# A change to a kernel

A Trainium2 kernel in raw Bass. Each change is traced through the code before it is run; then its result is given, and at the end why.

## The inputs

From the reference program:

~~~python
kernel_name = 'mk_prb_d1_jaxref_r8_2a11e2'
_drawn_inputs = setup_inputs
def setup_inputs(seed: int=0):
    np.random.seed(seed)
    _w = jnp.asarray
    def _L0_attn_setup():
        import jax, jax.numpy as jnp
        import numpy as np
        NUM_HEADS = 16
        def _rope_tables(seq_len, head_dim, dtype):
            pos = jnp.arange(seq_len, dtype=jnp.float32)
            inv = jnp.power(10000.0, -2.0 * jnp.arange(head_dim // 2, dtype=jnp.float32) / head_dim)
            ang = pos[:, None] * inv[None, :]
            cos = jnp.repeat(jnp.cos(ang), 2, axis=-1).astype(dtype)
            sin = jnp.repeat(jnp.sin(ang), 2, axis=-1).astype(dtype)
            return (cos[None, None], sin[None, None])
        def _rotate_half_interleaved(x):
            x2 = jnp.stack([-x[..., 1::2], x[..., ::2]], axis=-1)
            return x2.reshape(x.shape)
        key = jax.random.key(seed)
        k0, k1, k2, k3 = jax.random.split(key, 4)
        B, N, C = (2, 256, 128)
        s = 1.0 / np.sqrt(C)
        return {'x': jax.random.normal(k0, (B, N, C), dtype=jnp.float32), 'Wq': jax.random.normal(k1, (C, C), dtype=jnp.float32) * s, 'Wk': jax.random.normal(k2, (C, C), dtype=jnp.float32) * s, 'Wv': jax.random.normal(k3, (C, C), dtype=jnp.float32) * s}
    _L0_attn_in = _L0_attn_setup()
    def _L0_ffn_setup():
        import jax, jax.numpy as jnp
        import numpy as np
        B, S, E, H, NE, TOP_K = (4, 256, 128, 256, 8, 2)
        key = jax.random.key(seed)
        ks = jax.random.split(key, 5)
        s = 0.02
        return {'x': jax.random.normal(ks[0], (B, S, E), jnp.float32), 'w1': jax.random.normal(ks[1], (NE, E, H), jnp.float32) * s, 'b1': jnp.zeros((NE, H), jnp.float32), 'w2': jax.random.normal(ks[2], (NE, H, H), jnp.float32) * s, 'b2': jnp.zeros((NE, H), jnp.float32), 'w3': jax.random.normal(ks[3], (NE, H, E), jnp.float32) * s, 'b3': jnp.zeros((NE, E), jnp.float32), 'gate_w': jax.random.normal(ks[4], (E, NE), jnp.float32) * s, 'gate_b': jnp.zeros((NE,), jnp.float32)}
    _L0_ffn_in = _L0_ffn_setup()
    _d = {'L0_attn_x': _L0_attn_in['x'], 'L0_attn_Wq': _L0_attn_in['Wq'], 'L0_attn_Wk': _L0_attn_in['Wk'], 'L0_attn_Wv': _L0_attn_in['Wv'], 'L0_ffn_w1': _L0_ffn_in['w1'], 'L0_ffn_b1': _L0_ffn_in['b1'], 'L0_ffn_w2': _L0_ffn_in['w2'], 'L0_ffn_b2': _L0_ffn_in['b2'], 'L0_ffn_w3': _L0_ffn_in['w3'], 'L0_ffn_b3': _L0_ffn_in['b3'], 'L0_ffn_gate_w': _L0_ffn_in['gate_w'], 'L0_ffn_gate_b': _L0_ffn_in['gate_b']}
    _x0 = _d['L0_attn_x']
    _d['L0_attn_x'] = jax.random.normal(jax.random.fold_in(jax.random.key(seed), 1), (4, 1024, 128), dtype=_x0.dtype)
    del _x0
    return _d
def setup_inputs(seed=0):
    import zlib
    import numpy as np
    out = dict(_drawn_inputs(seed))
    spreads = {'L0_ffn_b1': (0.0, 0.8),
     'L0_ffn_b2': (0.0, 0.8),
     'L0_ffn_b3': (0.0, 0.333),
     'L0_ffn_gate_b': (0.0, 0.47)}
    factors = {'L0_ffn_w1': 8.0, 'L0_ffn_w2': 8.0, 'L0_ffn_w3': 8.0, 'L0_ffn_gate_w': 2.893}
    for name, (base, spread) in spreads.items():
        noise = np.random.default_rng([zlib.crc32(name.encode()), seed]).standard_normal(out[name].shape)
        drawn = base * np.exp(spread * noise) if base else spread * noise
        out[name] = jnp.asarray(drawn.astype(out[name].dtype))
    for name, factor in factors.items():
        out[name] = (out[name] * factor).astype(out[name].dtype)
    return out
~~~

## The kernel

This version passes the check below. Parts that the changes do not touch are left out, as marked.

~~~python
import concourse.bass as bass
from concourse import mybir
from contextlib import ExitStack
F32 = mybir.dt.float32
F32R = mybir.dt.float32r
I32 = mybir.dt.int32
U32 = mybir.dt.uint32
ACT = mybir.ActivationFunctionType
ALU = mybir.AluOpType
AX = mybir.AxisListType
P = 128
B, N, C = 4, 1024, 128
H, D = 16, 8
HG = 4
G = H // HG
STEPS = B * G
TILES = B * N // P
BT = N // P
HALF = N // 2
MT = N // P
SCALE = float(D) ** -0.5
EPS = 1e-5
E_, HID = 8, 256
ST = 256
# ... lines 25 to 30 left out
SPLIT = 8
SAFE_SCORE = 60.0
def build(nc, x, Wq, Wk, Wv, w1, b1, w2, b2, w3, b3, gw, gb, rope_cos, rope_sin, consts, out):
    ctx = ExitStack()
    with ctx:
# ... lines 36 to 45 left out
        x_all = sb("x_all", [P, TILES, C])
        xn_all = sb("xn_all", [P, TILES, C])
        v_all = sb("v_all", [P, STEPS, MT, HG * D])
        attn_all = sb("attn_all", [P, STEPS, BT, HG * D])
        cst = sb("cst", [P, 3 * P + 8 + 40 + 32 + H])
        ident, before, ones = cst[:, 0:P], cst[:, P:2 * P], cst[:, 2 * P:3 * P]
        prefer = cst[:, 384:392]
        iota_tile = cst[:, 392:432]
        iota_fill = cst[:, 432:464]
        head_of = cst[:, 464:480]
        k_st = sb("k_st", [P, N], F32R)
        q_mv = sb("q_mv", [P, HG, N], F32R)
        v_st = sb("v_st", [P, MT, HG, 32])
# ... lines 59 to 61 left out
        logits = sb("logits", [P, TILES, E_])
        gates = sb("gates", [P, TILES, 2])
        slot_i = sb("slot_i", [P, 2, TILES], I32)
        expert_i = sb("expert_i", [P, 40], I32)
# ... lines 66 to 75 left out
        xnT = pr[:, 3072:4096]
# ... lines 77 to 80 left out
        wT = sb("wT", [P, 5, C])
        part_hi = sb("part_hi", [P, 2, HALF], F32R)
        part_lo = sb("part_lo", [P, 2, HALF], F32R)
        stats = sb("stats", [P, TILES, 6])
# ... lines 85 to 91 left out
        flag_i = sb("flag_i", [1, 1], I32)
        row_max = sb("row_max", [P, MT, HG])
        shift_hi = sb("shift_hi", [P, MT, HG], F32R)
        shift_nt = sb("shift_nt", [P, 2 * MT, 2, HG])
        shift_rows = sb("shift_rows", [P, P])
        rt = sb("rt", [P, 12, TILES, E_])
        rs = sb("rs", [P, 8, TILES])
        rcmp = sb("rcmp", [P, 40, E_])
        r8 = sb("r8", [P, 4, E_])
        w1_sb = sb("w1_sb", [P, 2, HID])
        w2_sb = sb("w2_sb", [P, 2, 2, HID])
        w3_sb = sb("w3_sb", [P, 2, 2, C])
        xs_sb = sb("xs_sb", [P, 2, 2, C])
        xsT = sb("xsT", [P, 2, ST])
# ... lines 106 to 109 left out
        def bank(k, n=1):
            return ps[:, 512 * k:512 * (k + n)]
        trans_ps, v_ps = bank(0, 2), bank(6, 2)
# ... lines 113 to 125 stand in the diff
            l1_done l2_done l3_done g1_done g2_done y_made y_stored0 y_stored1
            squares_made norms_done norms_read bound_made bound_summed flag_made shift_zeroed mx_loaded mx_scores mx_read mx_made mx_turned mx_copied mx_stored
            gathered combined comb_chain out_ready out_stored attn_ended experts_ended""".split()
        S = {n: sem(n) for n in names}
# ... lines 130 to 136 left out
        def _(sp):
# ... lines 138 to 141 left out
            sp.dma_start(x_all[:, 0:BT, :], xv[:, 0]).then_inc(S["x_loaded0"], 16)
            for k, w in enumerate((Wq, Wk, Wv)):
                sp.dma_start(w_raw[:, k * C:(k + 1) * C], w).then_inc(S["small_loaded"], 16)
# ... lines 145 to 148 left out
            for b in range(1, B):
                sp.dma_start(x_all[:, b * BT:(b + 1) * BT, :], xv[:, b]).then_inc(S[f"x_loaded{b}"], 16)
# ... lines 151 to 162 left out
            with sp.Fori(0, B) as b:
                sp.wait_ge(S["xnb_made"], b * 1 + 1)
                sp.dma_start(xn_all[:, bass.ds(b * BT, BT), :], xnb).then_inc(S["xnb_saved"], 16)
# ... lines 166 to 171 left out
            for u in range(2):
                sp.wait_ge(parts_stored[u], 32 + 16 * 4 * B)
            def load_k(t, part, signal):
                cols = slice(part * HALF, (part + 1) * HALF)
                for strip, src in enumerate((khi_d, klo_d, khi_d)):
                    sp.dma_start(k_st[32 * strip:32 * strip + 32, cols].bitcast(F32),
                                 src[bass.ds(t * 32, 32), cols]).then_inc(signal, 16)
            def load_q(t, half, signal):
                cols = slice(half * HALF, (half + 1) * HALF)
                for strip, src in enumerate((qhi_d, qhi_d, qlo_d)):
                    for h in range(HG):
                        r = 32 * strip + D * h
                        sp.dma_start(q_mv[r:r + D, h, cols].bitcast(F32),
                                     src[bass.ds(t * 32 + D * h, D), cols]).then_inc(signal, 16)
            def load_shift(t, half, signal):
# ... lines 187 to 193 stand in the diff
                with sp.Fori(0, STEPS) as t:
                    sp.wait_ge(S["mx_scores"], t * (HG * MT) + 1)
# ... lines 196 to 198 left out
                sp.wait_ge(S["mx_stored"], 16 * MT * (STEPS + 1))
# ... lines 200 to 217 left out
            sp.wait_ge(S["x_scattered"], 16 * 2 * TILES)
            sp.wait_ge(S["routed"], 2)
            def load_tile(j, par, first):
                e = sp.value_load(expert_i[0:1, bass.ds(j, 1)], min_val=0, max_val=E_ - 1)
                if not first:
# ... lines 223 to 232 stand in the diff
                sp.dma_start(w3_sb[:, par], w3[bass.ds(e, 1)].rearrange("a (k p) n -> p (a k) n", p=P)).then_inc(w3_in[par], 16)
            load_tile(0, 0, True)
            load_tile(1, 1, True)
            with sp.Fori(0, (SLOT_TILES - 1) // 2) as i:
                load_tile(i * 2 + 2, 0, False)
# ... lines 238 to 251 stand in the diff
                    pool.wait_ge(S["hi_made"], b * 4 + (n + 1))
                    pool.wait_ge(parts_stored[u], b * 64 + 32 * (m + 1))
                    nc.gpsimd.tensor_tensor(part_lo[:, u, :], rot[:, u, :], part_hi[:, u, :].bitcast(F32),
                                            ALU.subtract).then_inc(S["lo_made"], 1)
            pool.wait_ge(S["x_zeroed"], 16 * (SLOT_ROOM // 4))
            pool.wait_ge(S["xnb_saved"], 16 + 16 * B)
            pool.wait_ge(S["routed"], 2)
            for i in range(TILES):
                for c in range(2):
                    nc.gpsimd.indirect_dma_start(
                        out=slots_x_d, out_offset=bass.IndirectOffsetOnAxis(ap=slot_i[:, c, i:i + 1].bitcast(U32), axis=0),
                        in_=xn_all[:, i, :], in_offset=None).then_inc(S["x_scattered"], 16)
            def store_y(j, par):
                pool.wait_ge(S["y_made"], j + 3)
                pool.dma_start(slots_y_d[bass.ds(j * ST, ST), :].rearrange("(k p) c -> p k c", p=P),
                               y_sb[:, par]).then_inc(y_stored[par], 16)
# ... lines 268 to 283 left out
        def _(act):
            act.sem_inc(S["v_copied"], 1)
            act.sem_inc(S["squares_made"], 2)
# ... lines 287 to 293 stand in the diff
                    ins = nc.scalar.activation(xnb[:, k, :], x_all[:, bass.ds(b * BT + k, 1), :].rearrange("p a c -> p (a c)"),
# ... lines 295 to 305 stand in the diff
                    act.wait_ge(parts_stored[u], b * 64 + 32 * (m + 1))
# ... lines 307 to 312 stand in the diff
            act.wait_ge(S["max_made"], 1)
            nc.scalar.activation(rt[:, 1], rt[:, 0], ACT.Exp).then_inc(S["exp_made"], 1)
            with act.If(act.value_load(flag_i[0:1, 0:1], min_val=0, max_val=1)):
                with act.Fori(0, STEPS) as t:
                    act.wait_ge(S["mx_copied"], t + 1)
                    for nt in range(MT):
                        act.dma_start(shift_d[bass.ds(t, 1), :, :, nt * P:(nt + 1) * P].rearrange("t a h n -> (t a h) n"),
                                      shift_rows[nt * 2 * HG:(nt + 1) * 2 * HG, :]).then_inc(S["mx_stored"], 16)
# ... lines 321 to 329 left out
            with act.Fori(0, SPLIT) as t:
                attention_exps(t)
# ... lines 332 to 341 stand in the diff
            gelus(0, 0)
            with act.Fori(0, (SLOT_TILES - 1) // 2) as i:
# ... lines 344 to 348 left out
        def _(dve):
            links = {}
            def link(ins, chain="dve_chain", base=None):
                links[chain] = links.get(chain, 0) + 1
                ins.then_inc(S[chain], 1)
                dve.wait_ge(S[chain], links[chain] if base is None else base + links[chain])
            dve.sem_inc(S["proj_read"], 2)
            dve.sem_inc(S["mx_read"], 2)
            dve.sem_inc(S["norms_read"], 1)
# ... lines 358 to 369 stand in the diff
            link(nc.vector.tensor_tensor(std[:, 1, :], stats[:, :, 1], stats[:, :, 4], ALU.subtract))
            link(nc.vector.scalar_tensor_tensor(std[:, 2, :], std[:, 1, :], 0.25, std[:, 1, :], ALU.mult, ALU.mult))
            link(nc.vector.tensor_tensor(std[:, 3, :], stats[:, :, 2], stats[:, :, 5], ALU.add))
            link(nc.vector.scalar_tensor_tensor(std[:, 0, :], std[:, 3, :], 1.0 / C, std[:, 2, :], ALU.mult, ALU.add))
            nc.vector.tensor_scalar(std[:, 1, :], std[:, 0, :], EPS, None, ALU.add).then_inc(S["stats_made"], 1)
            dve.wait_ge(S["wT_made"], 1)
            for k in range(3):
                src = v_ps[:, k * C:(k + 1) * C]
# ... lines 378 to 386 left out
            link(nc.vector.tensor_tensor(std[:, 3, :], std[:, 1, :], std[:, 2, :], ALU.mult))
            link(nc.vector.tensor_tensor(std[:, 2, :], std[:, 3, :], std[:, 0, :], ALU.add))
            link(nc.vector.tensor_scalar(std[:, 3, :], std[:, 2, :], 0.5, None, ALU.mult))
# ... lines 390 to 400 stand in the diff
                nc.vector.tensor_reduce(peak[:, n % 2, bass.ds(b * 2 + n // 2, 1)], trans_ps[0:H, HALF:N], AX.X, ALU.max)\
                    .then_inc(S["norms_read"], 1)
            with dve.Fori(0, B) as b:
                dve.wait_ge(S["trans_done"], b * 2 + 3)
                nc.vector.tensor_copy(xnT[:, 0:HALF], trans_ps[:, 0:HALF]).then_inc(S["xnT_made_v"], 1)
                for n in range(4):
# ... lines 407 to 410 left out
                    ins = nc.vector.tensor_tensor(t_sin, proj_ps[u][:, HALF:N], sin_sb[:, cols], ALU.mult)
                    ins.then_inc(S["proj_read"], 1)
                    dve.wait_ge(S["proj_read"], b * 4 + (n + 3))
                    dve.wait_ge(S["lo_made"], b * 4 + (n + 1))
# ... lines 415 to 428 stand in the diff
            dve.wait_ge(S["bound_summed"], 1)
# ... lines 430 to 483 stand in the diff
                        for nt in range(MT):
                            n = h * MT + nt
                            dve.wait_ge(S["mx_scores"], t * (HG * MT) + (n + 2))
                            nc.vector.tensor_reduce(row_max[:, nt, h:h + 1], score_ps[n % 2], AX.X, ALU.max, negate=True)\
                                .then_inc(S["mx_read"], 1)
                    dve.wait_ge(S["mx_read"], t * (HG * MT) + (HG * MT + 2))
                    nc.vector.tensor_copy(shift_hi[:], row_max[:]).then_inc(S["mx_made"], 1)
                    dve.wait_ge(S["mx_made"], t * 3 + 1)
                    nc.vector.tensor_copy(shift_nt[:, 0:MT, 0, :], shift_hi[:].bitcast(F32)).then_inc(S["mx_made"], 1)
                    nc.vector.tensor_tensor(shift_nt[:, 0:MT, 1, :], row_max[:], shift_hi[:].bitcast(F32), ALU.subtract).then_inc(S["mx_made"], 1)
                    dve.wait_ge(S["mx_turned"], t + 1)
                    dve.wait_ge(S["mx_stored"], t * (16 * MT) + 16 * MT)
                    nc.vector.tensor_copy(shift_rows[:], score_ps[2][:, 0:P]).then_inc(S["mx_copied"], 1)
            dve.wait_ge(S["v_copied"], B + 1)
# ... lines 498 to 505 left out
            def copy_o(t, half):
                dve.wait_ge(S["pv_done"], t * BLOCKS + (BLOCKS + (half + 1) * MT))
                nc.vector.tensor_copy(o_sb[:, half, :], o_ps[half]).then_inc(S["o_copied"], 1)
            def normalise(t, half):
                dve.wait_ge(S["o_turned"], t * 2 + (half + 1))
                o = o_ps[half].rearrange("p (k h d) -> p (k h) d", h=HG, d=32)
                nc.vector.reciprocal(o_rec[:], o[:, :, D:D + 1].rearrange("p a b -> p (a b)")).then_inc(S["norm_chain"], 1)
                dve.wait_ge(S["norm_chain"], t * 2 + (half + 1))
                nc.vector.tensor_tensor(attn_all[:, bass.ds(t, 1), 4 * half:4 * half + 4, :].rearrange("p a k (h d) -> p (a k h) d", d=D),
                                        o[:, :, 0:D], o_rec[:].rearrange("p (a b) -> p a b", b=1).to_broadcast([P, 4 * HG, D]),
                                        ALU.mult).then_inc(S["o_free"], 1)
                dve.wait_ge(S["o_free"], t * 2 + (half + 3))
            def combine(i):
                dve.wait_ge(S["gathered"], i * 128 + 128)
                for c in range(2):
                    for k in range(4):
                        xt = x_all[:, bass.ds(i * 4 + k, 1), :].rearrange("p a c -> p (a c)")
                        ins = nc.vector.scalar_tensor_tensor(xt, gath[:, 4 * c + k, :],
                                                             gates[:, bass.ds(i * 4 + k, 1), c], xt, ALU.mult, ALU.add)
# ... lines 525 to 530 stand in the diff
                if experts:
                    combine(t - SPLIT)
                if not last:
                    load_v(t + 1, 0)
                copy_o(t, 1)
# ... lines 536 to 541 stand in the diff
                dve.wait_ge(S["xs_turned"], j + 1)
                nc.vector.tensor_copy(xsT[:, par, :], xs_ps[par][:, 0:ST]).then_inc(S["xsT_made"], 1)
            def finish_y(j, par, first=False):
                e = dve.value_load(expert_i[0:1, bass.ds(j, 1)], min_val=0, max_val=E_ - 1)
                dve.wait_ge(S["l3_done"], j + 1)
                if not first:
                    dve.wait_ge(y_stored[par], (j - par) * 8)
                nc.vector.tensor_tensor(y_sb[:, par], y_ps[par][:, 0:2 * C].rearrange("p (k c) -> p k c", c=C),
                                        b3_sb[:, bass.ds(e, 1), :].to_broadcast([P, 2, C]), ALU.add).then_inc(S["y_made"], 1)
# ... lines 551 to 573 stand in the diff
            pe.sem_inc(S["trans_done"], 2)
            pe.sem_inc(S["mx_scores"], 1)
# ... lines 576 to 583 left out
            def norms(b, n):
                pe.wait_ge(S["squares_made"], b * 4 + (n + 3))
                pe.wait_ge(S["norms_read"], b * 4 + (n + 1))
                nc.tensor.matmul(trans_ps[0:H, HALF:N], head_r[:], squares[:, n % 2, :], start=True, stop=True)\
                    .then_inc(S["norms_done"], 1)
            with pe.Fori(0, B) as b:
                pe.wait_ge(S["norms_read"], b * 4 + 1)
                pe.wait_ge(S["xnb_made"], b * 1 + 1)
                pe.wait_ge(S["gate_copied"], b + 1)
                for k in range(BT):
                    ins = nc.tensor.transpose(trans_ps[:, k * C:(k + 1) * C], xnb[:, k, :], ident)
                    if k % 4 == 3:
# ... lines 596 to 605 stand in the diff
                    for s in range(2):
# ... lines 607 to 626 stand in the diff
                    pe.wait_ge(S["ka_loaded"], t * (16 * QK_LOADS) + 16 * QK_LOADS)
                    pe.wait_ge(S["q0_loaded"], t * (16 * Q_LOADS) + 16 * Q_LOADS)
                if j == 4:
                    pe.wait_ge(S["kb_loaded"], t * (16 * QK_LOADS) + 16 * QK_LOADS)
                if j == MT:
                    pe.wait_ge(S["q1_loaded"], t * (16 * Q_LOADS) + 16 * Q_LOADS)
                for pair in range(2):
                    u = 2 * j + pair
                    if u >= SCORE_RING:
                        pe.wait_ge(S["exp_done"], t * UNITS + (u - SCORE_RING + 1))
                    elif not first and u < 2:
                        pe.wait_ge(S["exp_done"], t * UNITS - (1 - u))
                    for s in range(2):
                        ins = nc.tensor.matmul(score_ps[u % SCORE_RING][:, s * HALF:(s + 1) * HALF],
                                               k_st[:, mt * P:(mt + 1) * P],
                                               q_mv[:, 2 * pair + s, half * HALF:(half + 1) * HALF], start=True, stop=True)
                    ins.then_inc(S["scores_done"], 1)
            def values(t, j):
# ... lines 645 to 648 left out
                if mt == 0:
                    pe.wait_ge(S["o_free"], t * 2 + (half + 1))
# ... lines 651 to 654 left out
            def turn(t, half):
                pe.wait_ge(S["o_copied"], t * 2 + (half + 1))
# ... lines 657 to 672 stand in the diff
                    for h in range(HG):
                        for nt in range(MT):
                            n = h * MT + nt
                            pe.wait_ge(S["mx_read"], t * (HG * MT) + (n + 1))
# ... lines 677 to 681 left out
                    nc.tensor.transpose(score_ps[2][:, 0:P], shift_nt[:].rearrange("p m a h -> p (m a h)"), ident)\
# ... lines 683 to 692 stand in the diff
                pe.wait_ge(xs_in[par], in_count(j, par))
                for k in range(2):
                    ins = nc.tensor.transpose(xs_ps[par][:, k * P:(k + 1) * P], xs_sb[:, par, k, :], ident)
                ins.then_inc(S["xs_turned"], 1)
            def layer1(j, par):
# ... lines 698 to 714 stand in the diff
                pe.wait_ge(S["y_made"], j + 1)
                for m in range(2):
                    for k in range(2):
                        ins = nc.tensor.matmul(y_ps[par][:, m * C:(m + 1) * C], h2[:, par, k, m * P:(m + 1) * P],
                                               w3_sb[:, par, k, :], start=(k == 0), stop=(k == 1))
                ins.then_inc(S["l3_done"], 1)
            pe.wait_ge(S["o_free"], 2 * SPLIT + 2)
# ... lines 722 to 742 stand in the diff
    import numpy as np
    d = np.arange(C) % D
# ... lines 745 to 776 left out
~~~

## The check

Each version is built for the chip and then run in the instruction-level simulator with its race detector on. The run must end, and the outputs must be finite and agree with the reference within bounds. A version can fail by a data race, a semaphore race, a deadlock, NaN or inf, wrong values, a read of memory that it has not written, or a refusal by the build. The simulator fills memory that was never written with NaN and refuses most reads of bytes that still belong to an earlier tile.

## Change 1, to the kernel above

~~~diff
--- before.py
+++ after.py
@@ -113,13 +113,13 @@
         proj_ps = [bank(2, 2), bank(4, 2)]
         score_ps = [bank(2 * k, 2) for k in range(SCORE_RING)]
         o_ps = [bank(6), bank(7)]
-        xs_ps, h1_ps = [bank(0), bank(1)], [bank(2), bank(3)]
-        h2_ps, y_ps = [bank(4), bank(5)], [bank(6), bank(7)]
+        xs_ps, y_ps = [bank(0), bank(1)], [bank(6), bank(7)]
+        h1_ps, h2_ps = [bank(2), bank(3)], [bank(4), bank(5)]
         names = """x_loaded0 x_loaded1 x_loaded2 x_loaded3 small_loaded weights_loaded bias_loaded
             wT_made wT_copied stats_made std_made std_fixed xnb_made xnb_saved xnT_made_v xnT_made_a
             trans_done proj_done proj_read rot_made hi_made lo_made parts_stored0 parts_stored1
             v_done v_copied gate_done gate_copied dve_chain dve_pro_chain
-            max_made exp_made masks_made prefix_made routed zero_made x_zeroed x_scattered
+            max_made exp_made masks_made prefix_made counts_read routed zero_made x_zeroed x_scattered
             st_init ka_loaded kb_loaded q0_loaded q1_loaded v_loaded scores_done exp_done pv_done
             o_copied o_turned o_free norm_chain
             w1_in0 w1_in1 w2_in0 w2_in1 w3_in0 w3_in1 xs_in0 xs_in1 xs_turned xsT_made
@@ -187,7 +187,7 @@
                 cols = slice(half * HALF, (half + 1) * HALF)
                 sp.dma_start(q_mv[3 * 32:3 * 32 + 2, :, cols].bitcast(F32),
                              shift_d[bass.ds(t, 1), :, :, cols].rearrange("t a h n -> (t a) h n")).then_inc(signal, 16)
-            sp.wait_ge(S["st_init"], 1)
+            sp.wait_ge(S["st_init"], 5)
             sp.wait_ge(S["shift_zeroed"], 16)
             sp.wait_ge(S["flag_made"], 1)
             with sp.If(sp.value_load(flag_i[0:1, 0:1], min_val=0, max_val=1)):
@@ -223,10 +223,10 @@
                     sp.wait_ge(S["xs_turned"], j - 1)
                 sp.dma_start(xs_sb[:, par], slots_x_d[bass.ds(j * ST, ST), :].rearrange("(k p) c -> p k c", p=P)).then_inc(xs_in[par], 16)
                 if not first:
-                    sp.wait_ge(S["l1_done"], j - 1)
+                    sp.wait_ge(S["l1_done"], j * 2 - 2)
                 sp.dma_start(w1_sb[:, par], w1[bass.ds(e, 1)].rearrange("a p n -> p (a n)")).then_inc(w1_in[par], 16)
                 if not first:
-                    sp.wait_ge(S["l2_done"], j - 1)
+                    sp.wait_ge(S["l2_done"], j * 2 - 2)
                 sp.dma_start(w2_sb[:, par], w2[bass.ds(e, 1)].rearrange("a (k p) n -> p (a k) n", p=P)).then_inc(w2_in[par], 16)
                 if not first:
                     sp.wait_ge(S["l3_done"], j - 1)
@@ -238,14 +238,19 @@
                 load_tile(i * 2 + 3, 1, False)
             attention_loads(SPLIT, STEPS - 1)
             ov = out.rearrange("b (k p) c -> p b k c", p=P)
-            for b in range(B):
-                sp.wait_ge(S["out_ready"], b + 1)
-                sp.dma_start(ov[:, b], x_all[:, b * BT:(b + 1) * BT, :]).then_inc(S["out_stored"], 16)
-            sp.wait_ge(S["out_stored"], 16 * B)
+            for n, (tile, tiles) in enumerate([(b * BT, BT) for b in range(B - 1)] + [((B - 1) * BT, BT // 2), (TILES - BT // 2, BT // 2)]):
+                sp.wait_ge(S["out_ready"], n + 1)
+                sp.dma_start(ov[:, tile // BT, tile % BT:tile % BT + tiles, :], x_all[:, tile:tile + tiles, :]).then_inc(S["out_stored"], 16)
+            sp.wait_ge(S["out_stored"], 16 * (B + 1))
         @block.gpsimd
         def _(pool):
             pool.sem_inc(S["lo_made"], 2)
             nc.gpsimd.memset(zeros[:], 0.0).then_inc(S["zero_made"], 1)
+            nc.gpsimd.memset(v_st[:], 0.0).then_inc(S["st_init"], 1)
+            nc.gpsimd.memset(shift_nt[:], 0.0).then_inc(S["st_init"], 1)
+            nc.gpsimd.memset(q_mv[:].bitcast(F32), 0.0).then_inc(S["st_init"], 1)
+            pool.wait_ge(S["st_init"], 4)
+            nc.gpsimd.memset(v_st[:, :, :, D:D + 1], 1.0).then_inc(S["st_init"], 1)
             with pool.Fori(0, B) as b:
                 for n in range(4):
                     u, m = n % 2, n // 2
@@ -287,7 +292,7 @@
             act.wait_ge(S["stats_made"], 1)
             nc.scalar.activation(std[:, 0, :], std[:, 1, :], ACT.Sqrt).then_inc(S["std_made"], 1)
             act.wait_ge(S["std_fixed"], 1)
-            with act.Fori(0, B) as b:
+            def normalise_rows(b):
                 act.wait_ge(S["trans_done"], b * 2 + 2)
                 act.wait_ge(S["xnb_saved"], b * 16 + 16)
                 for k in range(BT):
@@ -295,11 +300,9 @@
                                                ACT.Identity, bias=std[:, 3, bass.ds(b * BT + k, 1)],
                                                scale=std[:, 2, bass.ds(b * BT + k, 1)])
                 ins.then_inc(S["xnb_made"], 1)
+            def batch(b, last):
                 act.wait_ge(S["trans_done"], b * 2 + 4)
                 nc.scalar.activation(xnT[:, HALF:N], trans_ps[:, HALF:N], ACT.Copy).then_inc(S["xnT_made_a"], 1)
-                act.wait_ge(S["v_done"], b * 1 + 1)
-                nc.scalar.activation(v_all[:, bass.ds(b * G, G), :, :].rearrange("p g m c -> p m g c"),
-                                     v_ps.rearrange("p (m g c) -> p m g c", g=G, c=HG * D), ACT.Copy).then_inc(S["v_copied"], 1)
                 for n in range(4):
                     u, m = n % 2, n // 2
                     act.wait_ge(S["rot_made"], b * 4 + (n + 1))
@@ -307,6 +310,16 @@
                     nc.scalar.activation(part_hi[:, u, :], rot[:, u, :], ACT.Copy).then_inc(S["hi_made"], 1)
                     act.wait_ge(S["norms_done"], b * 4 + (n + 1))
                     nc.scalar.activation(squares[:, u, :], rot[:, u, :], ACT.Square).then_inc(S["squares_made"], 1)
+                    if n == 0:
+                        act.wait_ge(S["v_done"], b + 1)
+                        nc.scalar.activation(v_all[:, bass.ds(b * G, G), :, :].rearrange("p g m c -> p m g c"),
+                                             v_ps.rearrange("p (m g c) -> p m g c", g=G, c=HG * D), ACT.Copy).then_inc(S["v_copied"], 1)
+                    if n == 1 and not last:
+                        normalise_rows(b + 1)
+            normalise_rows(0)
+            with act.Fori(0, B - 1) as b:
+                batch(b, False)
+            batch(B - 1, True)
             act.sem_inc(S["mx_stored"], 16 * MT)
             act.wait_ge(S["shift_zeroed"], 16)
             act.wait_ge(S["flag_made"], 1)
@@ -332,10 +345,9 @@
             def gelus(j, par):
                 e = act.value_load(expert_i[0:1, bass.ds(j, 1)], min_val=0, max_val=E_ - 1)
                 for ready, signal, src, dst, bias in (("l1_done", "g1_done", h1_ps, h1, b1_sb), ("l2_done", "g2_done", h2_ps, h2, b2_sb)):
-                    act.wait_ge(S[ready], j + 1)
                     for k in range(2):
-                        ins = nc.scalar.activation(dst[:, par, k, :], src[par][:, k * ST:(k + 1) * ST], ACT.Gelu,
-                                                   bias=bias[:, bass.ds(e, 1), k])
+                        act.wait_ge(S[ready], j * 2 + (k + 1))
+                        ins = nc.scalar.activation(dst[:, par, k, :], src[k][:, 0:ST], ACT.Gelu, bias=bias[:, bass.ds(e, 1), k])
                     ins.then_inc(S[signal], 1)
             act.wait_ge(S["routed"], 2)
             act.wait_ge(S["wT_copied"], 1)
@@ -358,12 +370,11 @@
             dve.sem_inc(S["gate_copied"], 1)
             dve.sem_inc(S["o_free"], 2)
             dve.sem_inc(S["y_made"], 2)
-            for b in range(B):
-                dve.wait_ge(S[f"x_loaded{b}"], 16)
-                with dve.Fori(b * BT, (b + 1) * BT) as k:
-                    ins = nc.vector.bn_stats(stats[:, bass.ds(k, 1), :].rearrange("p a c -> p (a c)"),
-                                             x_all[:, bass.ds(k, 1), :].rearrange("p a c -> p (a c)"))
-                    ins.then_inc(S["dve_pro_chain"], 1)
+            nc.vector.memset(k_st[96:128, :].bitcast(F32), 1.0).then_inc(S["st_init"], 1)
+            for k in range(TILES):
+                if k % BT == 0:
+                    dve.wait_ge(S[f"x_loaded{k // BT}"], 16)
+                nc.vector.bn_stats(stats[:, k, :], x_all[:, k, :]).then_inc(S["dve_pro_chain"], 1)
             dve.wait_ge(S["dve_pro_chain"], TILES)
             link(nc.vector.tensor_tensor(std[:, 0, :], stats[:, :, 1], stats[:, :, 4], ALU.add))
             nc.vector.tensor_scalar(mean[:], std[:, 0, :], 0.5, None, ALU.mult)
@@ -390,11 +401,6 @@
             link(nc.vector.reciprocal(std[:, 2, :], std[:, 3, :]))
             nc.vector.scalar_tensor_tensor(std[:, 3, :], mean[:], -1.0, std[:, 2, :], ALU.mult, ALU.mult)\
                 .then_inc(S["std_fixed"], 1)
-            nc.vector.memset(shift_nt[:], 0.0)
-            nc.vector.memset(q_mv[:].bitcast(F32), 0.0)
-            nc.vector.memset(k_st[96:128, :].bitcast(F32), 1.0)
-            link(nc.vector.memset(v_st[:], 0.0))
-            nc.vector.memset(v_st[:, :, :, D:D + 1], 1.0).then_inc(S["st_init"], 1)
             dve.wait_ge(S["weights_loaded"], 64)
             def norm_peak(b, n):
                 dve.wait_ge(S["norms_done"], b * 4 + (n + 3))
@@ -415,14 +421,19 @@
                     dve.wait_ge(S["squares_made"], b * 4 + (n + 1))
                     nc.vector.tensor_tensor(rot[:, u, :], t_cos, t_sin, ALU.add).then_inc(S["rot_made"], 1)
                     dve.wait_ge(S["rot_made"], b * 4 + (n + 1))
-                    if n >= 1:
-                        norm_peak(b, n - 1)
+                    if n >= 3:
+                        norm_peak(b, n - 3)
                 dve.wait_ge(S["gate_done"], b * 1 + 1)
                 nc.vector.tensor_tensor(logits[:, bass.ds(b * BT, BT), :],
                                         trans_ps[:, 0:BT * E_].rearrange("p (k e) -> p k e", e=E_),
                                         gbias[:].rearrange("p (a e) -> p a e", a=1).to_broadcast([P, BT, E_]), ALU.add).then_inc(S["gate_copied"], 1)
-                norm_peak(b, 3)
+                for n in range(1, 4):
+                    norm_peak(b, n)
             dve.wait_ge(S["gate_copied"], B + 1)
+            def per_tile(a):
+                return a.rearrange("p (k a) -> p k a", a=1).to_broadcast([P, TILES, E_])
+            link(nc.vector.tensor_reduce(rs[:, 0], logits[:], AX.X, ALU.max))
+            nc.vector.tensor_tensor(rt[:, 0], logits[:], per_tile(rs[:, 0]), ALU.subtract).then_inc(S["max_made"], 1)
             dve.wait_ge(S["norms_read"], 4 * B + 1)
             link(nc.vector.tensor_reduce(bound[:, 0:2], peak[:], AX.X, ALU.max))
             nc.vector.tensor_tensor(bound[:, 2:3], bound[:, 0:1], bound[:, 1:2], ALU.mult).then_inc(S["bound_made"], 1)
@@ -430,54 +441,6 @@
             link(nc.vector.tensor_reduce(bound_row[:, 0:1], trans_ps[0:1, 512:512 + H], AX.X, ALU.max))
             link(nc.vector.tensor_scalar(bound_row[:, 1:2], bound_row[:, 0:1], (SAFE_SCORE / SCALE) ** 2, None, ALU.is_le))
             nc.vector.tensor_scalar(flag_i[:], bound_row[:, 1:2], -1.0, 1.0, ALU.mult, ALU.add).then_inc(S["flag_made"], 1)
-            def per_tile(a):
-                return a.rearrange("p (k a) -> p k a", a=1).to_broadcast([P, TILES, E_])
-            link(nc.vector.tensor_reduce(rs[:, 0], logits[:], AX.X, ALU.max))
-            nc.vector.tensor_tensor(rt[:, 0], logits[:], per_tile(rs[:, 0]), ALU.subtract).then_inc(S["max_made"], 1)
-            dve.wait_ge(S["exp_made"], 1)
-            link(nc.vector.tensor_reduce(rs[:, 1], rt[:, 1], AX.X, ALU.add))
-            link(nc.vector.reciprocal(rs[:, 2], rs[:, 1]))
-            link(nc.vector.tensor_tensor(rt[:, 2], rt[:, 1], per_tile(rs[:, 2]), ALU.mult))
-            prefer_b = prefer.rearrange("p (a e) -> p a e", a=1).to_broadcast([P, TILES, E_])
-            for c in range(2):
-                src, one = rt[:, 2 + c], rt[:, 4 + c]
-                link(nc.vector.tensor_reduce(gates[:, :, c], src, AX.X, ALU.max))
-                link(nc.vector.tensor_tensor(rt[:, 6], src, per_tile(gates[:, :, c]), ALU.is_equal))
-                link(nc.vector.tensor_tensor(rt[:, 7], rt[:, 6], prefer_b, ALU.mult))
-                link(nc.vector.tensor_reduce(rs[:, 3], rt[:, 7], AX.X, ALU.max))
-                link(nc.vector.tensor_tensor(one, rt[:, 7], per_tile(rs[:, 3]), ALU.is_equal))
-                if c == 0:
-                    link(nc.vector.scalar_tensor_tensor(rt[:, 3], one, -2.0, src, ALU.mult, ALU.add))
-            nc.vector.tensor_tensor(rt[:, 8], rt[:, 4], rt[:, 5], ALU.add).then_inc(S["masks_made"], 1)
-            dve.wait_ge(S["prefix_made"], 1)
-            pre = v_ps[:, 0:TILES * E_].rearrange("p (k e) -> p k e", e=E_)
-            tot = v_ps[:, 512:512 + TILES * E_].rearrange("p (k e) -> p k e", e=E_)
-            link(nc.vector.tensor_copy(rt[:, 9], tot))
-            nc.vector.memset(rt[:, 7], 1.0)
-            link(nc.vector.memset(rcmp[:], 1.0))
-            for e in range(E_):
-                ins = nc.vector.tensor_tensor_scan(rt[:, 10, :, e], rt[:, 7, :, e], rt[:, 9, :, e], 0.0, ALU.mult, ALU.add)
-            link(ins)
-            fill_b = iota_fill.rearrange("p (k a) -> p k a", a=1).to_broadcast([P, TILES, E_])
-            count_b = rt[:, 10, TILES - 1:TILES, :].to_broadcast([P, TILES, E_])
-            link(nc.vector.tensor_tensor(rt[:, 6], count_b, fill_b, ALU.is_gt))
-            link(nc.vector.tensor_reduce(r8[:, 0], rt[:, 6].rearrange("p k e -> p e k"), AX.X, ALU.add))
-            link(nc.vector.tensor_tensor_scan(r8[:, 1], rcmp[:, 0, :], r8[:, 0], 0.0, ALU.mult, ALU.add))
-            link(nc.vector.tensor_tensor(r8[:, 2], r8[:, 1], r8[:, 0], ALU.subtract))
-            link(nc.vector.tensor_scalar(r8[:, 3], r8[:, 2], float(ST), None, ALU.mult))
-            link(nc.vector.tensor_tensor(rt[:, 6], rt[:, 10], rt[:, 9], ALU.subtract))
-            link(nc.vector.tensor_tensor(rt[:, 7], rt[:, 6], pre, ALU.add))
-            link(nc.vector.tensor_tensor(rt[:, 6], rt[:, 7], r8[:, 3:4].to_broadcast([P, TILES, E_]), ALU.add))
-            for c in range(2):
-                link(nc.vector.tensor_tensor(rt[:, 7], rt[:, 4 + c], rt[:, 6], ALU.mult))
-                link(nc.vector.tensor_reduce(rs[:, 4 + c], rt[:, 7], AX.X, ALU.add))
-            nc.vector.tensor_copy(slot_i[:], rs[:, 4:6]).then_inc(S["routed"], 1)
-            link(nc.vector.tensor_tensor(rcmp[:], r8[:, 1:2].to_broadcast([P, 40, E_]),
-                                         iota_tile.rearrange("p (k a) -> p k a", a=1).to_broadcast([P, 40, E_]), ALU.is_le))
-            link(nc.vector.tensor_reduce(rt[:, 0].rearrange("p k e -> p (k e)")[:, 0:40], rcmp[:], AX.X, ALU.add))
-            nc.vector.tensor_scalar(expert_i[:], rt[:, 0].rearrange("p k e -> p (k e)")[:, 0:40], float(E_ - 1), None, ALU.min)\
-                .then_inc(S["routed"], 1)
-            dve.wait_ge(S["routed"], 2)
             with dve.If(dve.value_load(flag_i[0:1, 0:1], min_val=0, max_val=1)):
                 with dve.Fori(0, STEPS) as t:
                     for h in range(HG):
@@ -525,6 +488,11 @@
                     done = "combined" if c else "comb_chain"
                     ins.then_inc(S[done], 1)
                     dve.wait_ge(S[done], i * 1 + 1)
+            def finish_rows(tile, tiles):
+                b = tile // BT
+                k = tile % BT
+                xb = x_all[:, tile:tile + tiles, :].rearrange("p k (g c) -> p g k c", g=G)
+                nc.vector.tensor_tensor(xb, xb, attn_all[:, b * G:(b + 1) * G, k:k + tiles, :], ALU.add).then_inc(S["out_ready"], 1)
             def attention_outputs(t, last, experts):
                 copy_o(t, 0)
                 normalise(t, 0)
@@ -536,6 +504,52 @@
                 if not last:
                     load_v(t + 1, 1)
                 normalise(t, 1)
+            dve.wait_ge(S["exp_made"], 1)
+            link(nc.vector.tensor_reduce(rs[:, 1], rt[:, 1], AX.X, ALU.add))
+            link(nc.vector.reciprocal(rs[:, 2], rs[:, 1]))
+            link(nc.vector.tensor_tensor(rt[:, 2], rt[:, 1], per_tile(rs[:, 2]), ALU.mult))
+            prefer_b = prefer.rearrange("p (a e) -> p a e", a=1).to_broadcast([P, TILES, E_])
+            for c in range(2):
+                src, one = rt[:, 2 + c], rt[:, 4 + c]
+                link(nc.vector.tensor_reduce(gates[:, :, c], src, AX.X, ALU.max))
+                link(nc.vector.tensor_tensor(rt[:, 6], src, per_tile(gates[:, :, c]), ALU.is_equal))
+                link(nc.vector.tensor_tensor(rt[:, 7], rt[:, 6], prefer_b, ALU.mult))
+                link(nc.vector.tensor_reduce(rs[:, 3], rt[:, 7], AX.X, ALU.max))
+                link(nc.vector.tensor_tensor(one, rt[:, 7], per_tile(rs[:, 3]), ALU.is_equal))
+                if c == 0:
+                    link(nc.vector.scalar_tensor_tensor(rt[:, 3], one, -2.0, src, ALU.mult, ALU.add))
+            nc.vector.tensor_tensor(rt[:, 8], rt[:, 4], rt[:, 5], ALU.add).then_inc(S["masks_made"], 1)
+            dve.wait_ge(S["prefix_made"], 1)
+            pre = rt[:, 11]
+            nc.vector.tensor_copy(pre, o_ps[1][:, 0:TILES * E_].rearrange("p (k e) -> p k e", e=E_)).then_inc(S["counts_read"], 1)
+            nc.vector.tensor_copy(rt[:, 9], o_ps[1][:, TILES * E_:2 * TILES * E_].rearrange("p (k e) -> p k e", e=E_))\
+                .then_inc(S["counts_read"], 1)
+            dve.wait_ge(S["counts_read"], 2)
+            nc.vector.memset(rt[:, 7], 1.0)
+            link(nc.vector.memset(rcmp[:], 1.0))
+            for e in range(E_):
+                ins = nc.vector.tensor_tensor_scan(rt[:, 10, :, e], rt[:, 7, :, e], rt[:, 9, :, e], 0.0, ALU.mult, ALU.add)
+            link(ins)
+            fill_b = iota_fill.rearrange("p (k a) -> p k a", a=1).to_broadcast([P, TILES, E_])
+            count_b = rt[:, 10, TILES - 1:TILES, :].to_broadcast([P, TILES, E_])
+            link(nc.vector.tensor_tensor(rt[:, 6], count_b, fill_b, ALU.is_gt))
+            link(nc.vector.tensor_reduce(r8[:, 0], rt[:, 6].rearrange("p k e -> p e k"), AX.X, ALU.add))
+            link(nc.vector.tensor_tensor_scan(r8[:, 1], rcmp[:, 0, :], r8[:, 0], 0.0, ALU.mult, ALU.add))
+            link(nc.vector.tensor_tensor(r8[:, 2], r8[:, 1], r8[:, 0], ALU.subtract))
+            link(nc.vector.tensor_scalar(r8[:, 3], r8[:, 2], float(ST), None, ALU.mult))
+            link(nc.vector.tensor_tensor(rt[:, 6], rt[:, 10], rt[:, 9], ALU.subtract))
+            link(nc.vector.tensor_tensor(rt[:, 7], rt[:, 6], pre, ALU.add))
+            link(nc.vector.tensor_tensor(rt[:, 6], rt[:, 7], r8[:, 3:4].to_broadcast([P, TILES, E_]), ALU.add))
+            for c in range(2):
+                link(nc.vector.tensor_tensor(rt[:, 7], rt[:, 4 + c], rt[:, 6], ALU.mult))
+                link(nc.vector.tensor_reduce(rs[:, 4 + c], rt[:, 7], AX.X, ALU.add))
+            nc.vector.tensor_copy(slot_i[:], rs[:, 4:6]).then_inc(S["routed"], 1)
+            link(nc.vector.tensor_tensor(rcmp[:], r8[:, 1:2].to_broadcast([P, 40, E_]),
+                                         iota_tile.rearrange("p (k a) -> p k a", a=1).to_broadcast([P, 40, E_]), ALU.is_le))
+            link(nc.vector.tensor_reduce(rt[:, 0].rearrange("p k e -> p (k e)")[:, 0:40], rcmp[:], AX.X, ALU.add))
+            nc.vector.tensor_scalar(expert_i[:], rt[:, 0].rearrange("p k e -> p (k e)")[:, 0:40], float(E_ - 1), None, ALU.min)\
+                .then_inc(S["routed"], 1)
+            dve.wait_ge(S["routed"], 2)
             with dve.Fori(0, SPLIT) as t:
                 attention_outputs(t, False, False)
             def copy_xsT(j, par):
@@ -551,23 +565,27 @@
             dve.wait_ge(S["bias_loaded"], 16)
             copy_xsT(0, 0)
             copy_xsT(1, 1)
+            copy_xsT(2, 0)
             finish_y(0, 0, first=True)
-            copy_xsT(2, 0)
+            copy_xsT(3, 1)
             finish_y(1, 1, first=True)
-            copy_xsT(3, 1)
             with dve.Fori(1, (SLOT_TILES - 1) // 2) as i:
-                finish_y(i * 2, 0)
-                copy_xsT(i * 2 + 2, 0)
-                finish_y(i * 2 + 1, 1)
-                copy_xsT(i * 2 + 3, 1)
+                for par in range(2):
+                    copy_xsT(i * 2 + (2 + par), par)
+                    finish_y(i * 2 + par, par)
             finish_y(SLOT_TILES - 1, 0)
             with dve.Fori(SPLIT, STEPS - 1) as t:
                 attention_outputs(t, False, True)
-            attention_outputs(STEPS - 1, True, True)
-            dve.wait_ge(S["o_free"], 2 * STEPS + 2)
-            for b in range(B):
-                xb = x_all[:, b * BT:(b + 1) * BT, :].rearrange("p k (g c) -> p g k c", g=G)
-                nc.vector.tensor_tensor(xb, xb, attn_all[:, b * G:(b + 1) * G, :, :], ALU.add).then_inc(S["out_ready"], 1)
+            last = STEPS - 1
+            copy_o(last, 0)
+            normalise(last, 0)
+            combine(last - SPLIT)
+            for b in range(B - 1):
+                finish_rows(b * BT, BT)
+            finish_rows((B - 1) * BT, BT // 2)
+            copy_o(last, 1)
+            normalise(last, 1)
+            finish_rows((B - 1) * BT + BT // 2, BT // 2)
         @block.tensor
         def _(pe):
             pe.sem_inc(S["pv_done"], BLOCKS)
@@ -596,10 +614,6 @@
                         ins.then_inc(S["trans_done"], 1)
                 pe.wait_ge(S["xnT_made_v"], b * 1 + 1)
                 pe.wait_ge(S["xnT_made_a"], b * 1 + 1)
-                pe.wait_ge(S["v_copied"], b + 1)
-                for k in range(BT):
-                    ins = nc.tensor.matmul(v_ps[:, k * C:(k + 1) * C], xnT[:, k * C:(k + 1) * C], wT[:, 4, :], start=True, stop=True)
-                ins.then_inc(S["v_done"], 1)
                 for n in range(4):
                     u, m = n % 2, n // 2
                     pe.wait_ge(S["proj_read"], b * 4 + (n + 1))
@@ -607,20 +621,29 @@
                         ins = nc.tensor.matmul(proj_ps[u][:, s * HALF:(s + 1) * HALF], wT[:, 2 * u + s, :],
                                                xnT[:, m * HALF:(m + 1) * HALF], start=True, stop=True)
                     ins.then_inc(S["proj_done"], 1)
-                    if n >= 1:
-                        norms(b, n - 1)
+                    if n == 1:
+                        pe.wait_ge(S["v_copied"], b + 1)
+                        for k in range(BT):
+                            ins = nc.tensor.matmul(v_ps[:, k * C:(k + 1) * C], xnT[:, k * C:(k + 1) * C], wT[:, 4, :],
+                                                   start=True, stop=True)
+                        ins.then_inc(S["v_done"], 1)
+                    if n >= 2:
+                        norms(b, n - 2)
                 for k in range(BT):
                     ins = nc.tensor.matmul(trans_ps[:, k * E_:(k + 1) * E_], xnT[:, k * C:(k + 1) * C], gw_sb[:], start=True, stop=True)
                 ins.then_inc(S["gate_done"], 1)
+                norms(b, 2)
                 norms(b, 3)
             pe.wait_ge(S["bound_made"], 1)
             nc.tensor.matmul(trans_ps[0:1, 512:512 + H], bound[:, 2:3], ident[0:H, 0:H], start=True, stop=True).then_inc(S["bound_summed"], 1)
-            pe.wait_ge(S["masks_made"], 1)
+            def count_tokens():
+                pe.wait_ge(S["masks_made"], 1)
+                masks = rt[:, 8].rearrange("p k e -> p (k e)")
+                nc.tensor.matmul(o_ps[1][:, 0:TILES * E_], before, masks, start=True, stop=True)
+                nc.tensor.matmul(o_ps[1][:, TILES * E_:2 * TILES * E_], ones, masks, start=True, stop=True).then_inc(S["prefix_made"], 1)
             pe.wait_ge(S["v_copied"], B + 1)
-            masks = rt[:, 8].rearrange("p k e -> p (k e)")
-            nc.tensor.matmul(v_ps[:, 0:TILES * E_], before, masks, start=True, stop=True)
-            nc.tensor.matmul(v_ps[:, 512:512 + TILES * E_], ones, masks, start=True, stop=True).then_inc(S["prefix_made"], 1)
-            pe.wait_ge(S["routed"], 2)
+            pe.wait_ge(S["gate_copied"], B + 1)
+            pe.wait_ge(S["flag_made"], 1)
             def scores(t, j, first=False):
                 half, mt = divmod(j, MT)
                 if j == 0:
@@ -657,16 +680,29 @@
                 for k in range(4):
                     ins = nc.tensor.transpose(o_ps[half][:, k * P:(k + 1) * P], o_sb[:, half, k * P:(k + 1) * P], ident)
                 ins.then_inc(S["o_turned"], 1)
-            def step(t, last):
+            def step(t, first, last, count=False):
                 for j in range(BLOCKS):
                     if j < BLOCKS - 1:
                         scores(t, j + 1)
                     elif not last:
                         scores(t + 1, 0)
+                    if count and j == MT:
+                        pe.wait_ge(S["counts_read"], 2)
                     values(t, j)
+                    if count and j == MT - 2:
+                        count_tokens()
+                    if j == 1 and not first:
+                        turn(t - 1, 1)
                     if j == MT + 2:
                         turn(t, 0)
-                turn(t, 1)
+                if last:
+                    turn(t, 1)
+            def attention(lo, hi, count):
+                scores(lo, 0, first=True)
+                step(lo, True, False, count)
+                with pe.Fori(lo + 1, hi - 1) as t:
+                    step(t, False, False)
+                step(hi - 1, False, True)
             with pe.If(pe.value_load(flag_i[0:1, 0:1], min_val=0, max_val=1)):
                 with pe.Fori(0, STEPS) as t:
                     pe.wait_ge(S["mx_loaded"], t * (16 * 30) + 16 * 30)
@@ -683,10 +719,7 @@
                         .then_inc(S["mx_turned"], 1)
                 pe.wait_ge(S["mx_read"], STEPS * HG * MT + 2)
                 pe.wait_ge(S["mx_copied"], STEPS)
-            scores(0, 0, first=True)
-            with pe.Fori(0, SPLIT - 1) as t:
-                step(t, False)
-            step(SPLIT - 1, True)
+            attention(0, SPLIT, True)
             def in_count(j, par):
                 return (j - par) * 8 + 16
             def turn_rows(j, par):
@@ -698,17 +731,16 @@
                 pe.wait_ge(w1_in[par], in_count(j, par))
                 pe.wait_ge(S["xsT_made"], j + 1)
                 for m in range(2):
-                    ins = nc.tensor.matmul(h1_ps[par][:, m * ST:(m + 1) * ST], w1_sb[:, par, m * P:(m + 1) * P],
-                                           xsT[:, par, :], start=True, stop=True)
-                ins.then_inc(S["l1_done"], 1)
+                    nc.tensor.matmul(h1_ps[m][:, 0:ST], w1_sb[:, par, m * P:(m + 1) * P],
+                                     xsT[:, par, :], start=True, stop=True).then_inc(S["l1_done"], 1)
             def layer2(j, par):
                 pe.wait_ge(w2_in[par], in_count(j, par))
                 pe.wait_ge(S["g1_done"], j + 1)
                 for m in range(2):
                     for k in range(2):
-                        ins = nc.tensor.matmul(h2_ps[par][:, m * ST:(m + 1) * ST], w2_sb[:, par, k, m * P:(m + 1) * P],
+                        ins = nc.tensor.matmul(h2_ps[m][:, 0:ST], w2_sb[:, par, k, m * P:(m + 1) * P],
                                                h1[:, par, k, :], start=(k == 0), stop=(k == 1))
-                ins.then_inc(S["l2_done"], 1)
+                    ins.then_inc(S["l2_done"], 1)
             def layer3(j, par):
                 pe.wait_ge(w3_in[par], in_count(j, par))
                 pe.wait_ge(S["g2_done"], j + 1)
@@ -722,21 +754,18 @@
             pe.wait_ge(S["exp_done"], SPLIT * UNITS)
             turn_rows(0, 0)
             layer1(0, 0)
+            turn_rows(1, 1)
             layer2(0, 0)
-            turn_rows(1, 1)
             with pe.Fori(0, (SLOT_TILES - 1) // 2) as i:
                 for k in range(2):
                     layer1(i * 2 + (1 + k), 1 - k)
+                    turn_rows(i * 2 + (2 + k), k)
                     layer3(i * 2 + k, k)
                     layer2(i * 2 + (1 + k), 1 - k)
-                    turn_rows(i * 2 + (2 + k), k)
             layer3(SLOT_TILES - 1, 0)
             pe.wait_ge(S["xsT_made"], SLOT_ROOM)
             pe.wait_ge(S["y_made"], SLOT_TILES + 2)
-            scores(SPLIT, 0, first=True)
-            with pe.Fori(SPLIT, STEPS - 1) as t:
-                step(t, False)
-            step(STEPS - 1, True)
+            attention(SPLIT, STEPS, False)
 _INS = ['L0_attn_x', 'L0_attn_Wq', 'L0_attn_Wk', 'L0_attn_Wv', 'L0_ffn_w1', 'L0_ffn_b1', 'L0_ffn_w2', 'L0_ffn_b2',
         'L0_ffn_w3', 'L0_ffn_b3', 'L0_ffn_gate_w', 'L0_ffn_gate_b']
 def _constants():
~~~

### Trace

1. The hunks in order:
- Bank lists: `h1_ps` and `h2_ps` keep banks 2-5 but will be indexed by output half. `counts_read` is new.
- SP waits for `st_init` 5, not 1. Its `l1_done` and `l2_done` waits become `j * 2 - 2`.
- The output goes in five DMAs over `x_all`. `out_stored` becomes 80.
- Pool zeroes `v_st`, `shift_nt`, `q_mv`, then writes ones into `v_st`.
- ACT gets `normalise_rows` and `batch`, with the `v_all` copy after n = 0. `gelus` waits per half.
- DVE: `k_st` memset first, `bn_stats` unrolled, old memsets removed, `norm_peak` later, softmax maximum earlier.
- DVE: the routing block, ending in `dve.wait_ge(S["routed"], 2)`, moves from before the `flag_i` branch to before the attention loop. It reads bank 7 through `counts_read`.
- DVE: expert order changes, and `finish_rows` makes the tail.
- PE: v matmuls after n = 1, norms one later, `count_tokens` inside step 0, `turn(t - 1, 1)` inside step t, `l1_done`/`l2_done` per half, and new expert order.

2. `st_init`. Pool adds three and DVE one. `pool.wait_ge(S["st_init"], 4)` is met only by all four, and the ones memset gives 5, as SP waits. Does DVE's `load_v` meet a late Pool memset of `v_st`? In the batch loop DVE executes `dve.wait_ge(S["lo_made"], b * 4 + (n + 1))`. The last trip asks 16, which is 2 initial plus 14 Pool subtractions, all issued after the memsets. The Trainium skill's GPSIMD page cautions that consecutive Pool instructions are no barrier between cores. Each core is FIFO, however, and an instruction completes only when all eight signal, so a later completed increment covers the memsets. Whether these buffers share bytes with an earlier one is in lines left out.

3. Batch loop, b = 0. ACT runs `normalise_rows(0)` with `trans_done` 2 and `xnb_saved` 16. PE transposes, then projections 0 and 1 (`proj_read` 1 and 2, both available), then v matmuls (`v_copied` 1). ACT waits `v_done` 1 after squares 0, which needs nothing further from ACT. `normalise_rows(1)` asks `trans_done` 4 and `xnb_saved` 32: batch 0 transposed and saved. The last trip, `batch(B - 1, True)`, skips the look-ahead.

4. Do the norms form a cycle? `norms(b, 1)` at n = 3 waits `norms_read` 4b+2, which is `norm_peak(b, 0)`. DVE runs that after `rot` 3, which needs projection 3 (issued just before) and `squares_made` 4b+4, i.e. squares 1. Squares 1 needs `norms_done` 4b+2, the previous batch. Squares 3 needs norms 1. Gate matmuls follow, then norms 2 waits for `norm_peak(b, 1)`, which DVE runs after `gate_done`. No cycle. Bank 1 is rewritten only after each peak read, and the gate output is in bank 0.

5. DVE flag branch. The writer is `nc.vector.tensor_scalar(flag_i[:], bound_row[:, 1:2], -1.0, 1.0, ALU.mult, ALU.add).then_inc(S["flag_made"], 1)`. The next DVE line after the change is `with dve.If(dve.value_load(flag_i[0:1, 0:1], min_val=0, max_val=1)):`. Which wait lies between them? Formerly there were the `link` waits and `dve.wait_ge(S["routed"], 2)`: later DVE completions, covering the earlier write. All of them went with the moved block. The last wait DVE passes is the `link` for `bound_row[:, 1:2]`, which orders the input of the flag write, not the flag.

6. Could queue order cover that read? The Trainium skill's PSUM page says the sequencer waits only for prior engine instructions to be dispatched, not to complete, and the VectorE page says the drain does not make a same-engine read-after-write safe. SP, PE and ACT all have `wait_ge(S["flag_made"], 1)` before their own load; DVE alone has none. So the load of 4 bytes at `flag_i` is unordered with the write, on every run, since the branch is always evaluated. A stale value could also send DVE down a different branch from the other engines.

7. PE entering attention. Without `routed`, are banks 0-7 free? `gate_copied` 5 covers bank 0. `flag_made` follows the `bound_row` read of bank 1 and all `proj_ps` reads on DVE. `v_copied` 5 frees banks 6-7. PE reads no `expert_i` in the printed lines.

8. `count_tokens` at j = 6 of step 0 writes bank 7, columns 0:256 and 256:512, one bank exactly. Both matmuls have `start=True`; the second clears bits, not data, and neither region accumulates. DVE copies to `rt[:, 11]` (index 11 of 12) and `rt[:, 9]`. PE waits `counts_read` 2 at j = 8 before `values` writes `o_ps[1]`. Does DVE block earlier? It needs `exp_made`, which ACT gives before attention. `load_v(0, ...)` is not in the printed lines; those between `def copy_o` and the loop do not call it, so its position is in lines 498 to 505, left out.

9. `turn(t - 1, 1)` after j = 1. It waits `o_copied` 2t. `values(t, 8)` waits `o_free` 2t+2, which is `normalise(t - 1, 1)`, so bank 7 is not overwritten early. For t = 1 the values are 2 and 4. DVE reaches both copies and `load_v(t, 1)` without that turn. The final step turns at its end.

10. Experts. `layer1(j + 1)` follows `layer2(j)`, whose `g1_done` j+1 frees banks 2-3. `layer2(j)` follows `layer3(j - 1)`, whose `g2_done` j frees banks 4-5. `turn_rows(2, 0)` follows `layer1(1, 1)` with `xsT_made` 2, so bank 0 is read. SP for tile 2 waits `l1_done` 2, i.e. tile 0 done, and for tile 3 waits 4. Tile 3's rows need `l3_done` 1 first, and `layer3(0, 0)` precedes `turn_rows(3, 1)`. DVE copies 2 before finishing 0, and that turn precedes layer 3 of tile 0. Closed.

11. Tail. The output pieces are (0,8), (8,8), (16,8), (24,4), (28,4), with `out_ready` 1 to 5 in the same order. `normalise(15, 0)` ends by waiting `o_free` 33 and covers row tiles 24-27. `combine(7)` waits its last increment. `normalise(15, 1)` waits 34 before tiles 28-31. Shapes are [P, 4, 8 or 4, 32] on both sides.

12. Weighing. The counts, banks and orders of the redesign hold where printed. The one fault is the DVE load of `flag_i` straight after DVE's own write, with no wait on `flag_made`. It is schedule-independent and precedes attention. The forecast is a data race reported on `flag_i`. A pass would need the load treated as ordered behind the engine's writes.

Verdict before the run: it fails with a data race (chance of passing: 14 in 100).

### Result

The version failed with a data race.

~~~text
RaceCondition: Single-core race (core 0)
READ(flag_i) without proper synchronization with prior op WRITE(flag_i) which is DVE instruction #134, but this READ is only synchronized with DVE instructions through #133.
Prior Instruction I-2158 : DVE TensorScalarPtr wait:S[dve_chain]>=14 out=[dt.int32@flag_i_set:[[1, 1], [1, 1]]] in=[dt.float32@bound_row_set+1:[[2, 1], [1, 1]], -1, 1] op0=AluOpType.mult reverse0=False op1=AluOpType.add reverse1=False apply_transpose=False is_tensor_scalar_addr=False is_scalar_tensor_tensor=False is_tensor_tensor_scan=False negate_second_output=False  update:S[flag_made]++1
Current Instruction I-2160 : DVE TensorLoad out=[R[DVE_tmp_load_flag_i_2159]] in=[dt.int32@flag_i_set:[[1, 1], [1, 1]]] 
~~~

## Trying a fix

Steps 5 and 6 found this. The WRITE, I-2158, is the `tensor_scalar` into `flag_i`, DVE instruction #134; the READ, I-2160, is the `dve.If` load, synchronized only through #133. DVE needs its own `flag_made` wait there, as SP, PE and ACT already have.

~~~diff
--- before.py
+++ after.py
@@ -442,4 +442,5 @@
             link(nc.vector.tensor_scalar(bound_row[:, 1:2], bound_row[:, 0:1], (SAFE_SCORE / SCALE) ** 2, None, ALU.is_le))
             nc.vector.tensor_scalar(flag_i[:], bound_row[:, 1:2], -1.0, 1.0, ALU.mult, ALU.add).then_inc(S["flag_made"], 1)
+            dve.wait_ge(S["flag_made"], 1)
             with dve.If(dve.value_load(flag_i[0:1, 0:1], min_val=0, max_val=1)):
                 with dve.Fori(0, STEPS) as t:
~~~

The flag write itself raises `flag_made` to 1, so the wait orders the load behind instruction #134. That write needs only earlier DVE results, and the wait adds no increment and no cycle. Attention, the moved routing block, the expert order and the tail come after the failing load and may hide a second fault. Their printed counts close, but the position of `load_v(0, ...)` rests on left-out lines. A pass is likely. Chance of passing: 84 in 100.

The patched version passed the check.

The pass confirms that the added `dve.wait_ge(S["flag_made"], 1)` is enough; the patched version was not run on a chip. The patch cures the fault and gives up no part of the change, since the load must follow the flag write anyway. The other hunks passed together, and no run tested one alone. The forecast named the place of `load_v(0, ...)` as resting on left-out lines.

## Why change 1 failed

In program order DVE's write to its own flag comes first, but program order does not complete it before the register load. The Trainium skill's PSUM and VectorE pages carry that rule, as step 6 applies it. Before the change, waits on later DVE completions in the routing block covered the write. A chip could load a stale flag and send DVE down another branch than the other engines; not run.

The trace in hindsight. The forecast was right, and by the real cause: steps 5 and 6 decided it and hold but for one detail. Step 5 says that all the waits went with the moved block; the `link` on `rs[:, 0]` went up with the softmax maximum instead, to before the flag write, so it too no longer stands between the write and the load. Recounted: `lo_made` 16 is 2 plus 14 subtractions, `st_init` reaches 5, tile 3 waits `l1_done` 4, and the last `o_free` values are 33 and 34. Steps 3 and 4 take starting values of `xnb_saved` and `norms_done` that stand in left-out lines. Step 2 left shared bytes open and step 8 left the place of `load_v` open; the pass of the patched version shows that neither fails the check, and settles nothing about the chip.

To carry over. When a block of instructions is moved past a branch on the same engine, list the waits that leave with it, and check that the register load feeding the branch still stands behind an explicit drain or a wait that covers the engine's own write to that flag, such as one on the completion of that write or of a later compute instruction of the same engine.
